# A change to a kernel

A Trainium2 kernel in raw Bass. Each change is traced through the code before it is run; then its result is given, and at the end why.

## The inputs

The reference program's inputs, by name, type and shape:

~~~text
L0_attn_a_x: float32 [2, 1024, 128]
L0_attn_a_lnq_s: float32 [128]
L0_attn_a_lnq_b: float32 [128]
L0_attn_a_Wq: float32 [128, 1024]
L0_attn_a_bq: float32 [1024]
L0_attn_a_lnk_s: float32 [128]
L0_attn_a_lnk_b: float32 [128]
L0_attn_a_Wk: float32 [128, 1024]
L0_attn_a_bk: float32 [1024]
L0_attn_a_lnv_s: float32 [128]
L0_attn_a_lnv_b: float32 [128]
L0_attn_a_Wv: float32 [128, 1024]
L0_attn_a_bv: float32 [1024]
L0_attn_a_Wo: float32 [1024, 128]
L0_attn_a_bo: float32 [128]
L0_attn_a_lnm_s: float32 [128]
L0_attn_a_lnm_b: float32 [128]
L0_attn_a_W1: float32 [128, 256]
L0_attn_a_b1: float32 [256]
L0_attn_a_W2: float32 [256, 128]
L0_attn_a_b2: float32 [128]
L0_attn_b_W_Q: float32 [16, 64, 128]
L0_attn_b_b_Q: float32 [16, 64]
L0_attn_b_W_K: float32 [16, 64, 128]
L0_attn_b_b_K: float32 [16, 64]
L0_attn_b_W_V: float32 [16, 64, 128]
L0_attn_b_b_V: float32 [16, 64]
L0_attn_b_W_O: float32 [16, 128, 64]
L0_attn_b_b_O: float32 [128]
L0_ffn_gate_w: float32 [128, 8]
L0_ffn_gate_b: float32 [8]
L0_ffn_w1: float32 [8, 128, 512]
L0_ffn_b1: float32 [8, 512]
L0_ffn_w2: float32 [8, 512, 128]
L0_ffn_b2: float32 [8, 128]
L0_ffn_ws1: float32 [128, 512]
L0_ffn_bs1: float32 [512]
L0_ffn_ws2: float32 [512, 128]
L0_ffn_bs2: float32 [128]
~~~

## The kernel

This version passes the check below. Parts that the changes do not touch are left out, as marked.

~~~python
from contextlib import ExitStack
import concourse.bass as bass
from concourse import mybir
F32 = mybir.dt.float32
F16 = mybir.dt.float16
U32 = mybir.dt.uint32
ALU = mybir.AluOpType
ACT = mybir.ActivationFunctionType
AX = mybir.AxisListType
P = 128
B, S, D = 2, 1024, 128
TOK = B * S
NT = TOK // P
NG = TOK // 512
H, HD = 16, 64
PAIRS = H // 2
NIT = PAIRS * B
KT = S // P
NC = S // 512
U = NC * KT
E, HID = 8, 512
NE = E + 1
HT = HID // P
WS = 64.0
EPS = 1e-5
MASK = -999.0
SCALE_A = float(D) ** -0.5
SCALE_B = float(HD) ** -0.5
QB, KB, KA, QA = range(4)
# ... lines 30 to 34 left out
def extras(u, first, last):
    out = []
    lead = 4 if first else 0
    if first and u < 4:
        out += [("N", i) for i in ((AHEAD,), (AHEAD + 1,), (AHEAD + 2,), (AHEAD + 3, AHEAD + 4))[u]]
    if not last:
        if u == lead:
            out.append(("Q", 0))
        if u == lead + 1:
            out.append(("K", 0))
# ... lines 45 to 57 stand in the diff
        done = sum(n for v, n in steps.items() if v < u)
# ... lines 59 to 75 stand in the diff
def at(n, value):
    return isinstance(n, int) and n == value
def ring_base(n, first):
    return PRO if first else n * R1 + (PRO + R0 - R1)
def build(nc, t, out):
    with ExitStack() as ctx:
        def sb(name, shape, dt):
            return ctx.enter_context(nc.sbuf_tensor(name, shape, dt))
        def sem(name):
            return ctx.enter_context(nc.semaphore(name))
        ps = ctx.enter_context(nc.psum_tensor("ps", [P, 8, 512], F32))
        x = sb("x", [P, NT, D], F32)
        xn = sb("xn", [P, NT, D], F32)
        xs = [sb(f"xs{v}", [P, 2, TOK], F16) for v in range(3)]
        xT32 = xs[1][:].rearrange("p a n -> p (a n)").bitcast(F32)
        wh = sb("wh", [P, 3, H * HD], F16)
        wl = sb("wl", [P, 3, H * HD], F16)
        wo = sb("wo", [P, PAIRS, D], F32)
        bqk = sb("bqk", [P, 2, PAIRS], F32)
        bv = sb("bv", [P, H * HD], F32)
        bo = sb("bo", [P, D], F32)
        w1h = sb("w1h", [P, NE, HID], F16)
        w1l = sb("w1l", [P, NE, HID], F16)
# ... lines 99 to 106 stand in the diff
        gb = sb("gb", [P, E], F32)
        ln_sb = sb("ln_sb", [P, 4, 2], F32)
        mw1 = sb("mw1", [P, 2 * D], F32)
        mw2 = sb("mw2", [P, 2, D], F32)
        mb1 = sb("mb1", [P, 2], F32)
        mb2 = sb("mb2", [P, D], F32)
# ... lines 113 to 126 stand in the diff
        mxp = sb("mxp", [P, KT, 2, 2], F32)
        mtmp = sb("mtmp", [P, NC, 4, 2], F32)
        mneg = sb("mneg", [P, NC, 2, 4], F16)
        mrow = sb("mrow", [8, NC, P], F16)
# ... lines 131 to 147 left out
        fb2 = f[0:2].rearrange("p a n -> p (a n)")[:, 0:NE * D]
        fb2h = pair[0:2].rearrange("p a n -> p (a n)")[:, 0:NE * D]
# ... lines 150 to 156 left out
        mx8 = gate_buffer(NT * E, NT, 8)
        eq = gate_buffer(2 * NT * E, 2, NT, E)
        comb = gate_buffer(4 * NT * E, E, NT)
        combs = gate_buffer(5 * NT * E, E, NT)
        pt_flat = pt[:].rearrange("p a b n -> p (a b n)")
        tmp_tok = pt_flat[:, 0:NT * D].rearrange("p (t d) -> p t d", t=NT)
        tmp_m = xs[2][:].rearrange("p a n -> p (a n)").bitcast(F32).rearrange("p (t d) -> p t d", t=NT)
        h1T = heads[1][:].rearrange("p a b n -> p (a b n)").bitcast(F32).rearrange("p (i n) -> p i n", i=2)
        h32 = pt_flat.rearrange("p (r n) -> p r n", r=8)
        hsplit = [heads[b][:].rearrange("p a b n -> p (a b n)")[:, 0:2 * HT * 512]
                  .rearrange("p (s i n) -> p s i n", s=2, i=HT) for b in range(2)]
        loads = {}
# ... lines 169 to 175 stand in the diff
        w_lo = sem("w_lo")
        small_hi = sem("small_high")
        small_lo = sem("small_low")
# ... lines 179 to 181 left out
        class Norm:
            STEPS = 14
            def __init__(self, name, src, dst, before, twice=None):
                self.src, self.dst, self.before, self.twice = src, dst, before, twice
# ... lines 186 to 196 left out
            def dve_stats(self, e, g):
                e.wait_ge(*self.before[g])
                for i in range(4 * g, 4 * g + 4):
                    nc.vector.bn_stats(st[:, i, :], self.src[:, i, :]).then_inc(self.stats, 1)
                e.wait_ge(self.stats, 9 * g + 4)
                for i in range(4 * g, 4 * g + 4):
                    nc.vector.bn_aggr(mv[:, i, :], st[:, i, :]).then_inc(self.stats, 1)
                e.wait_ge(self.stats, 9 * g + 8)
                r = slice(4 * g, 4 * g + 4)
                nc.vector.tensor_scalar(var[:, r], mv[:, r, 1], EPS, None, ALU.add).then_inc(self.stats, 1)
            def act_root(self, e, g):
                e.wait_ge(self.stats, 9 * g + 9)
                nc.scalar.activation(std[:, 4 * g:4 * g + 4], var[:, 4 * g:4 * g + 4], ACT.Sqrt).then_inc(self.root, 1)
            def dve_norm(self, e, g):
                e.wait_ge(self.root, g + 1)
                nc.vector.reciprocal(rstd[:, 4 * g:4 * g + 4], std[:, 4 * g:4 * g + 4]).then_inc(self.done, 1)
                e.wait_ge(self.done, 5 * g + 1)
                for i in range(4 * g, 4 * g + 4):
                    nc.vector.tensor_scalar(self.dst[:, i, :], self.src[:, i, :], mv[:, i, 0:1], rstd[:, i:i + 1],
                                            ALU.subtract, ALU.mult).then_inc(self.done, 1)
            def dve_stats2(self, e, g):
                r = slice(4 * g, 4 * g + 4)
                nc.vector.tensor_tensor(var2[:, r], mv[:, r, 1], rstd[:, r], ALU.mult).then_inc(self.var2, 1)
                e.wait_ge(self.var2, 3 * g + 1)
                nc.vector.tensor_tensor(var2[:, r], var2[:, r], rstd[:, r], ALU.mult).then_inc(self.var2, 1)
# ... lines 222 to 226 left out
            def dve_norm2(self, e, g):
# ... lines 228 to 231 left out
                for i in range(4 * g, 4 * g + 4):
                    nc.vector.tensor_scalar(self.twice[:, i, :], self.dst[:, i, :], rstd2[:, i:i + 1], None,
                                            ALU.mult).then_inc(self.done2, 1)
        class Turn:
# ... lines 236 to 261 left out
            def act(self, e, g):
                e.wait_ge(self.full, g + 1)
                for v, (scale, offset, out32, split) in enumerate(self.variants):
                    q = g * self.n + v
                    if split is not None:
                        nc.scalar.activation(split[:, 0, 512 * g:512 * g + 512], ps[:, self.banks[g], :], ACT.Identity,
                                             bias=offset, scale=scale).then_inc(self.hi, 1)
                    if out32 is None and q >= 4:
                        e.wait_ge(self.lo, q - 3)
                    nc.scalar.activation(self.out32(g, v), ps[:, self.banks[g], :], ACT.Identity,
                                         bias=offset, scale=scale).then_inc(self.f32, 1)
            def dve(self, e, g):
                for v, (_, _, _, split) in enumerate(self.variants):
# ... lines 275 to 278 left out
                    nc.vector.tensor_tensor(lo, self.out32(g, v), hi, ALU.subtract).then_inc(self.lo, 1)
        class Attention:
            def __init__(self, name, scale, masked, xq, xk, xv, y, turn, w_sem, wo_sem, rows, last_bank):
# ... lines 282 to 285 left out
                def s(what):
                    return sem(f"{name}_{what}")
# ... lines 288 to 300 left out
                self.max_rows = [s(f"max_rows{c}") for c in range(NC)]
                self.scores = s("scores")
                self.probs = s("probs")
# ... lines 304 to 309 stand in the diff
                self.y_added = s("y_added")
            def freed(self, use, n):
                kind, i = use
# ... lines 313 to 325 left out
            def slot(self, number, parity):
                k = 2 * ((number + parity) % 2)
                return ps[:, k:k + 2, :]
            def pe(self, e):
# ... lines 330 to 339 left out
                e.wait_ge(rows_ready, self.rows)
# ... lines 341 to 351 left out
            def pe_iteration(self, e, n, p, b, first, last):
# ... lines 353 to 356 left out
                for u in range(U):
                    c, kt = divmod(u, KT)
# ... lines 359 to 361 left out
                    if kt == 0 and c == 1:
                        e.wait_ge(self.max_rows[1], 32 * (n + 1))
                    for h in range(2):
                        if not (first and u == 0):
                            e.wait_ge(self.probs, 2 * U * n + 2 * u + h - 1)
                        self.pe_scores(e, b, h, c, kt)
# ... lines 368 to 374 stand in the diff
                        e.wait_ge(*self.freed(*chain[k]))
                        self.pe_use(e, use, n, p, b, k)
                        k += 1
                    if u > 0:
                        self.pe_pv(e, n, b, u - 1)
                    elif not first:
                        self.pe_pv(e, n - 1, 1 - b, U - 1)
            def pe_use(self, e, use, n, p, b, k):
                kind, i = use
                slot = self.ring_slot(n, b, k)
                p1, b1 = p + b if not at(n, -1) else 0, 1 - b
# ... lines 386 to 392 left out
                elif kind == "T":
                    e.wait_ge(self.mneg_ready, 2 * (n + 1) + 1 if i == 0 else 2 * n + 2)
                    nc.tensor.transpose(slot[0:8, 0, 0:64].bitcast(F16),
                                        mneg[:, i].rearrange("p h t -> p (h t)"), ident16[:]).then_inc(self.ring_full, 1)
# ... lines 397 to 413 left out
            def pe_v(self, e, p, b, slot):
                hi, lo = (w[:, 2, bass.ds(p * P, P)] for w in (wh, wl))
                for i in range(KT):
                    cols = slice(b * S + P * i, b * S + P * i + P)
                    o = slot[:, i // 4, P * (i % 4):P * (i % 4) + P]
                    nc.tensor.matmul(o, self.x3[2][:, 0, cols], hi, start=True, stop=False)
                    nc.tensor.matmul(o, self.x3[2][:, 0, cols], lo, start=False, stop=False)
                    last = nc.tensor.matmul(o, self.x3[2][:, 1, cols], hi, start=False, stop=True)
                last.then_inc(self.ring_full, 1)
            def pe_m(self, item, slot):
                i, half = divmod(item, 2)
                masked = self.masked and i == 0 and half == 1
                for h in range(2):
                    r = slice(HD * h, HD * h + HD)
                    last = nc.tensor.matmul(slot[:, h, :], pair[r, QH, P * i:P * i + P], pair[r, KH, 512 * half:512 * half + 512],
# ... lines 429 to 448 stand in the diff
                e.wait_ge(self.probs, 2 * U * n + 2 * u + 2)
                if u == 0:
                    e.wait_ge(self.v_ready, n + 1)
                if kt == 0 and not (at(n, 0) and c == 0):
                    e.wait_ge(self.o_copied, 2 * n + c)
                for h in range(2):
                    last = nc.tensor.matmul(ps[HD * h:HD * h + HD, 6, :], vb[b][:, kt, HD * h:HD * h + HD], pt[:, u % 4, h, :],
                                            start=(kt == 0), stop=(kt == KT - 1), skip_group_check=True)
# ... lines 457 to 468 stand in the diff
                for k in range(4):
                    last = nc.tensor.matmul(slot[:, 0, P * k:P * k + P], att[:, i, P * k:P * k + P],
                                            wo[:, p, :] if isinstance(p, int) else wo[:, bass.ds(p, 1), :].rearrange("p a n -> p (a n)"),
                                            start=True, stop=True)
                last.then_inc(self.ring_full, 1)
            def act_prologue(self, e):
                for k, use in enumerate(PROLOGUE):
                    self.act_use(e, use, -1, 0, 1, k, k)
            def act(self, e):
# ... lines 478 to 482 left out
                with e.Fori(0, NIT // 2 - 1) as j:
                    self.act_iteration(e, 2 * j + 1, j, 1, False, False)
# ... lines 485 to 490 stand in the diff
                    nc.scalar.activation(wh[:, i, :], self.raw_weights(i), ACT.Copy, scale=WS).then_inc(self.wsplit_hi, 1)
            def act_iteration(self, e, n, p, b, first, last):
                k, base = 0, ring_base(n, first)
# ... lines 494 to 500 stand in the diff
                        self.act_copy_o(e, n - 1, 1)
                    if u == KT:
# ... lines 503 to 508 stand in the diff
                    if u >= 4:
                        c, kt = divmod(u - 4, KT)
                        e.wait_ge(self.summed, 14 * n + 7 * c + max(kt, 1))
                    else:
                        e.wait_ge(self.summed, 14 * n - 14 + 7 + U // 2 - 4 + u)
                for h in range(2):
                    e.wait_ge(self.scores, 2 * U * n + 2 * u + h + 1)
                    nc.scalar.activation(pt[:, u % 4, h, :], ps[:, 4 + h, :], ACT.Exp,
                                         scale=self.scale).then_inc(self.probs, 1)
            def act_use(self, e, use, n, p, b, k, number):
                kind, _ = use
                if kind not in "QK":
                    return
                slot = self.ring_slot(n, b, k)
# ... lines 523 to 527 left out
                offset = bqk[:, which, p1:p1 + 1] if isinstance(p1, int) else bqk[:, which, bass.ds(p1, 1)]
# ... lines 529 to 533 left out
                nc.scalar.activation(hi.rearrange("p (a n) -> p a n", a=2), slot, ACT.Identity,
                                     bias=offset, scale=1.0 / WS).then_inc(self.hi_ready, 1)
                nc.scalar.activation(f[:, which, :].rearrange("p (a n) -> p a n", a=2), slot, ACT.Identity,
                                     bias=offset, scale=1.0 / WS).then_inc(self.f_ready, 1)
            def act_copy_o(self, e, n, c):
                e.wait_ge(self.pv, U * n + KT * c + KT)
# ... lines 540 to 543 left out
                nc.scalar.activation(ou[:, c, :], ps[:, 6, :], ACT.Copy).then_inc(self.o_copied, 1)
            def dve_weights(self, e):
                for i in range(3):
                    e.wait_ge(self.wsplit_hi, i + 1)
                    nc.vector.scalar_tensor_tensor(out=wl[:, i, :], in0=self.raw_weights(i), scalar=WS, in1=wh[:, i, :],
                                                   op0=ALU.mult, op1=ALU.subtract).then_inc(self.wsplit_lo, 1)
            def dve(self, e):
                for k, use in enumerate(PROLOGUE):
                    self.dve_use(e, use, -1, 0, 1, k, k)
                    if use == ("V", 0):
# ... lines 554 to 557 left out
                nc.vector.tensor_tensor(y[:], y[:], bo[:].rearrange("p (a n) -> p a n", a=1).broadcast_to([P, NT, D]),
                                        ALU.add).then_inc(self.y_init, 1)
                self.dve_iteration(e, 0, 0, 0, True, False)
                with e.Fori(0, NIT // 2 - 1) as j:
# ... lines 562 to 568 stand in the diff
                self.dve_add_y(e, NIT, 1, 1, self.last_y, NIT * R1 + (PRO + R0 - R1) - self.ahead + 1)
            ahead = R1 - len(ring_of(False, True))
            def raw_weights(self, i):
                return (acc[:, 0].rearrange("p h n -> p (h n)"), acc[:, 1].rearrange("p h n -> p (h n)"),
                        ou[:].rearrange("p c n -> p (c n)"))[i]
            def dve_iteration(self, e, n, p, b, first, last):
# ... lines 575 to 581 stand in the diff
                            continue
                        self.dve_use(e, use, n, p, b, k, base + k)
                        k += 1
                    if last and ("dve", u) in self.beside:
                        self.beside["dve", u](e)
            def dve_use(self, e, use, n, p, b, k, number):
                kind, i = use
                slot = self.ring_slot(n, b, k)
                if kind in "QK":
# ... lines 591 to 594 left out
                    nc.vector.tensor_tensor(lo, f[:, which, :], hi, ALU.subtract).then_inc(self.lo_ready, 1)
                    return
                e.wait_ge(self.ring_full, number + 1)
                if kind == "V":
                    b1, p1 = 1 - b, (p + b if not at(n, -1) else 0)
                    if not at(n, -1) and not at(n, 0):
                        e.wait_ge(self.pv, U * n)
                    offset = bv[:, p1 * P:p1 * P + P] if isinstance(p1, int) else bv[:, bass.ds(p1 * P, P)]
                    nc.vector.scalar_tensor_tensor(
                        out=vb[b1][:], in0=slot.rearrange("p a (t n) -> p (a t) n", n=P), scalar=1.0 / WS,
                        in1=offset.rearrange("p (a n) -> p a n", a=1).broadcast_to([P, KT, P]),
                        op0=ALU.mult, op1=ALU.add).then_inc(self.v_ready, 1)
                elif kind in "MN":
                    m = n + 1 if kind == "M" else n
                    t_, half = divmod(i, 2)
                    nc.vector.tensor_reduce(mxp[:, t_, :, half], slot, AX.X, ALU.max).then_inc(self.max_ready, 1)
                    if t_ % 4 == 3 and half == 1:
# ... lines 612 to 616 left out
                        nc.vector.tensor_scalar(mneg[:, c].rearrange("p h t -> p t h"), mtmp[:, c], -1.0, None,
                                                ALU.mult).then_inc(self.mneg_ready, 1)
                elif kind == "T":
# ... lines 620 to 622 left out
                    nc.vector.tensor_copy(mrow[:, i, :], slot[0:8, 0, 0:64].bitcast(F16)).then_inc(self.mrow_ready, 1)
                elif kind == "Y":
                    self.dve_add_y(e, n, i, b if i == 0 else 1 - b, slot, None)
            def dve_normalise(self, e, n, i, piece):
                chunk = 2 * n if i == 0 else 2 * n - 1
                if piece == 0:
                    e.wait_ge(self.sums, chunk + 1)
                cols = slice(P * piece, P * piece + P)
                nc.vector.reciprocal(att[:, i, cols], ps[:, 7, cols]).then_inc(self.rec_ready, 1)
                if piece == 3:
                    e.wait_ge(self.rec_ready, 4 * chunk + 4)
                    e.wait_ge(self.o_copied, chunk + 1)
                    nc.vector.tensor_tensor(att[:, i, :], ou[:, i, :], att[:, i, :], ALU.mult).then_inc(self.att_ready, 1)
            def dve_add_y(self, e, n, i, b, slot, full):
# ... lines 637 to 643 left out
                first = b * KT + 4 * i
# ... lines 645 to 653 left out
            def pool_iteration(self, e, n):
                for c in range(NC):
                    if not at(n, 0):
                        e.wait_ge(self.sums, 2 * (n - 1) + c + 1)
                    for kt in range(1, KT):
                        u = KT * c + kt
                        e.wait_ge(self.probs, 2 * U * n + 2 * u + 2)
                        one = pt[:, (u - 1) % 4] if kt == 1 else acc[:, c]
                        if kt > 1:
                            e.wait_ge(self.summed, 14 * n + 7 * c + kt - 1)
                        nc.gpsimd.tensor_tensor(acc[:, c], one, pt[:, u % 4], ALU.add).then_inc(self.summed, 1)
            def sp(self, e):
# ... lines 666 to 677 left out
            def sp_assemble(self, e, m, b):
                e.wait_ge(self.lo_ready, 2 * m + 2)
                for h in range(2):
                    r = slice(HD * h, HD * h + HD)
                    for dst, src in ((heads[b][0:HD, h, QB:KA + 1, :], pair[r, QH:KH + 1, :]),
                                     (heads[b][HD:P, h, KA:QA + 1, :], pair[r, KH:QL + 1, :]),
                                     (heads[b][0:HD, h, QA, :], pair[r, QH, :])):
                        e.dma_start(dst, src).then_inc(self.assembled, 16)
# ... lines 686 to 690 left out
        class Mlp:
# ... lines 692 to 699 left out
            def pe_up(self, e, g):
                if g == 0:
                    e.wait_ge(loads["mlp"], 16 * 4)
                e.wait_ge(self.turn.f32, g + 1)
                for i in range(2):
                    k = 2 * g + i
                    if k == 0:
                        e.wait_ge(self.attn.probs, 2 * U * NIT)
                    elif k == 1:
                        e.wait_ge(self.attn.o_copied, 2 * NIT)
# ... lines 710 to 727 left out
            def dve_b2(self, e):
                e.wait_ge(loads["mlp"], 16 * 4)
                nc.vector.tensor_tensor(x[:], x[:], mb2[:].rearrange("p (a n) -> p a n", a=1).broadcast_to([P, NT, D]),
                                        ALU.add).then_inc(self.x_b2, 1)
            def dve_h(self, e, g):
                e.wait_ge(self.x_b2, 1)
                e.wait_ge(self.attn.y_added, 2 * NIT - 3 + g)
# ... lines 735 to 742 left out
        class Moe:
            def __init__(self, name, turn):
                self.turn = turn
                def s(what):
                    return sem(f"{name}_{what}")
# ... lines 748 to 772 left out
            def pe(self, e, after):
                self.pe_down(e, 0, 2)
                e.wait_ge(*self.turn.ready(NG - 1))
# ... lines 776 to 790 left out
            def pe_up(self, e, ex, c, start):
                for i in range(HT):
# ... lines 793 to 801 left out
                    nc.tensor.matmul(ps[:, i, :], lo, xs[0][:, 0, cols], start=False, stop=True).then_inc(self.up, 1)
            def pe_down(self, e, ex, c):
# ... lines 804 to 808 left out
                for i in range(4):
                    o = ps[:, 4 + c % 2, P * i:P * i + P]
                    cols = slice(P * i, P * i + P)
                    for q in range(HT):
                        if isinstance(ex, int):
                            hi, lo = (w[:, ex, P * q:P * q + P] for w in (w2h, w2l))
                        else:
                            hi, lo = (w[:].rearrange("p e n -> p (e n)")[:, bass.ds(ex * HID + P * q, P)] for w in (w2h, w2l))
                        nc.tensor.matmul(o, hs[:, 0, q, cols], hi, start=(q == 0), stop=False)
# ... lines 818 to 840 stand in the diff
                else:
                    e.wait_ge(self.gelu, 16 * ex)
                    nc.scalar.copy(spare[:, 3:4], spare[:, 0:1])
                    src = fb1[:, ex, :] if isinstance(ex, int) else \
                        fb1[:].rearrange("p e n -> p (e n)")[:, bass.ds(ex * HT, HT)]
                    nc.scalar.copy(now_b1[:], src).then_inc(self.b1_ready, 1)
                e.wait_ge(self.b1_ready, ex + 1)
            def act_chunk(self, e, ex, c, high=False):
                for i in range(HT):
                    k = 4 * c + i
                    if not (at(ex, 0) and k < 8):
                        e.wait_ge(self.lo, 16 * ex + k - 7)
                    e.wait_ge(self.up, 16 * ex + k + 1)
                    if high:
                        if i == 0:
                            e.wait_ge(self.down, 4 * ex + c - 1)
                        nc.scalar.activation(hsplit[c % 2][:, 0, i, :], ps[:, i, :], ACT.Gelu, bias=now_b1[:, i:i + 1],
                                             scale=1.0 / WS).then_inc(self.last_hi, 1)
                    nc.scalar.activation(h32[:, k % 8, :], ps[:, i, :], ACT.Gelu, bias=now_b1[:, i:i + 1], scale=1.0 / WS)\
                        .then_inc(self.gelu, 1)
            def dve(self, e, between, after):
                self.dve_combine(e, 0, 1)
                self.dve_split(e, 0, 3, False)
                self.dve_combine(e, 0, 2)
# ... lines 865 to 873 stand in the diff
                        self.dve_split(e, NE - 1, c + 1, False)
                    self.dve_combine(e, NE - 1, c)
                    after(c)
            def x_ready(self, g):
                return self.combined, 4 * (self.NK - NG + g + 1)
            def dve_gate(self, e):
                g = self.gate
                e.wait_ge(self.logits, 1)
                nc.vector.scalar_tensor_tensor(out=lg[:], in0=ps[:, 6, 0:NT * E].rearrange("p (t e) -> p t e", t=NT),
                                               scalar=1.0 / WS,
                                               in1=gb[:].rearrange("p (a e) -> p a e", a=1).broadcast_to([P, NT, E]),
                                               op0=ALU.mult, op1=ALU.add).then_inc(g, 1)
# ... lines 886 to 888 left out
                e.wait_ge(g, self.G_MAX)
                for i in range(NT):
                    nc.vector.max_index(ix8[:, i, :], mx8[:, i, :], lg[:, i, :]).then_inc(g, 1)
# ... lines 892 to 897 stand in the diff
                e.wait_ge(g, n + 1)
                nc.vector.reciprocal(g1[:], gden[:]).then_inc(g, 1)
                e.wait_ge(g, n + 2)
                nc.vector.tensor_tensor(g2[:], ge[:], g1[:], ALU.mult).then_inc(g, 1)
                e.wait_ge(g, n + 3)
                io = iota[:].rearrange("p (a e) -> p a e", a=1).broadcast_to([P, NT, E])
                for k in range(2):
                    nc.vector.tensor_tensor(eq[:, k], io, ixf[:, :, k:k + 1].broadcast_to([P, NT, E]), ALU.is_equal).then_inc(g, 1)
                e.wait_ge(g, n + 5)
                for k, w in enumerate((g1, g2)):
                    nc.vector.tensor_tensor(eq[:, k], eq[:, k], w[:].rearrange("p (t a) -> p t a", a=1).broadcast_to([P, NT, E]),
                                            ALU.mult).then_inc(g, 1)
# ... lines 910 to 912 left out
                nc.vector.tensor_scalar(combs[:], comb[:], 1.0 / WS, None, ALU.mult).then_inc(g, 1)
# ... lines 914 to 918 left out
            def dve_split(self, e, ex, c, start):
# ... lines 920 to 922 left out
                for i in range(HT):
# ... lines 924 to 931 left out
                    nc.vector.tensor_tensor(hs[:, 1, i, :], src, hs[:, 0, i, :], ALU.subtract).then_inc(self.lo, 1)
            def dve_combine(self, e, ex, c):
# ... lines 934 to 937 left out
                for i in range(4):
# ... lines 939 to 945 left out
                    nc.vector.scalar_tensor_tensor(out=x[:, tile, :], in0=ps[:, 4 + c % 2, P * i:P * i + P], scalar=w,
                                                   in1=x[:, tile, :], op0=ALU.mult, op1=ALU.add).then_inc(self.combined, 1)
# ... lines 948 to 953 left out
        mlp = Mlp(turn_m, attn_a)
# ... lines 955 to 958 left out
        norm_b = Norm("b", x, xn, [moe1.x_ready(g) for g in range(NG)])
# ... lines 960 to 967 left out
        def act_expert_weights(e, ex):
            e.wait_ge(staged[ex % 3], 32 * (ex // 3 + 1))
            nc.scalar.activation(w1h[:, ex, :], stage[:, ex % 3, 0:HID], ACT.Copy, scale=WS).then_inc(w_hi, 1)
            nc.scalar.activation(w2h[:, ex, :], stage[:, ex % 3, HID:2 * HID], ACT.Copy, scale=WS).then_inc(w_hi, 1)
        def dve_expert_weights(e, ex):
            for i, (hi, lo) in enumerate(((w1h, w1l), (w2h, w2l))):
                e.wait_ge(w_hi, 2 * ex + i + 1)
                nc.vector.scalar_tensor_tensor(out=lo[:, ex, :], in0=stage[:, ex % 3, HID * i:HID * i + HID], scalar=WS,
                                               in1=hi[:, ex, :], op0=ALU.mult, op1=ALU.subtract).then_inc(w_lo, 1)
        def act_small_weights(e):
            e.wait_ge(loads["gate"], 16 * 2)
            e.wait_ge(loads["ffn"], 16 * 3)
            nc.scalar.activation(gwh[:], gw[:], ACT.Copy, scale=WS).then_inc(small_hi, 1)
            nc.scalar.activation(fb2h, fb2, ACT.Copy, scale=WS).then_inc(small_hi, 1)
        def dve_small_weights(e):
            e.wait_ge(small_hi, 2)
            nc.vector.scalar_tensor_tensor(out=gwl[:], in0=gw[:], scalar=WS, in1=gwh[:], op0=ALU.mult, op1=ALU.subtract)\
# ... lines 985 to 991 stand in the diff
            attn_a.beside["act", u] = lambda e, ex=ex: act_expert_weights(e, ex)
            attn_a.beside["dve", u] = lambda e, ex=ex: dve_expert_weights(e, ex)
        attn_a.beside["act", 15] = act_small_weights
        attn_a.beside["dve", 15] = dve_small_weights
        attn_a.beside["dve", 6] = mlp.dve_b2
        for attn, norm in ((attn_a, norm_m), (attn_b, norm_f2)):
            attn.beside["dve", 10] = lambda e, norm=norm: [norm.dve_stats(e, g) for g in range(2)]
            attn.beside["act", 11] = lambda e, norm=norm: [norm.act_root(e, g) for g in range(2)]
            attn.beside["dve", 11] = lambda e, norm=norm: [norm.dve_norm(e, g) for g in range(2)]
# ... lines 1001 to 1007 left out
        def load_expert(e, ex):
            w1, w2 = (t["fw1"][ex - 1], t["fw2"][ex - 1]) if ex > 0 else (t["fws1"], t["fws2"])
            e.dma_start(stage[:, ex % 3, 0:HID], w1).then_inc(staged[ex % 3], 16)
            e.dma_start(stage[:, ex % 3, HID:2 * HID].rearrange("p (i n) -> p i n", i=HT),
# ... lines 1012 to 1014 left out
        def _(sp):
            for g in range(NG):
# ... lines 1017 to 1025 stand in the diff
            sp.dma_start(gb[:], t["gb"].partition_broadcast(P)).then_inc(loads["gate"], 16)
            sp.dma_start(fb1[:], t["fb1"]).then_inc(loads["ffn"], 16)
            sp.dma_start(mw1[:], t["mw1"]).then_inc(loads["mlp"], 16)
            sp.dma_start(mw2[:], t["mw2"].rearrange("(i p) n -> p i n", p=P)).then_inc(loads["mlp"], 16)
            sp.dma_start(mb1[:], t["mb1"]).then_inc(loads["mlp"], 16)
            sp.dma_start(mb2[:], t["mb2"].partition_broadcast(P)).then_inc(loads["mlp"], 16)
            attn_a.sp(sp)
            for r in range(2):
                sp.dma_start(fb2[r:r + 1, :], t["fb2"]).then_inc(loads["ffn"], 16)
            for ex in range(3, NE):
                sp.wait_ge(w_lo, 2 * (ex - 2))
                load_expert(sp, ex)
            sp.wait_ge(attn_a.y_added, Attention.Y_DONE)
            load_attention(sp, "b", loads["wb"], loads["wob"])
            attn_b.sp(sp)
            for g in range(NG):
                sp.wait_ge(*moe2.x_ready(g))
                sp.dma_start(out.rearrange("b (t p) d -> p (b t) d", p=P)[:, 4 * g:4 * g + 4, :],
                             x[:, 4 * g:4 * g + 4, :]).then_inc(stored, 16)
            sp.wait_ge(stored, 16 * NG)
        @block.gpsimd
        def _(pool):
            nc.gpsimd.memset(ones[:], 1.0).then_inc(const_ready, 1)
# ... lines 1049 to 1051 left out
            nc.gpsimd.memset(ones16[:], 1.0).then_inc(const_ready, 1)
            pool.wait_ge(const_ready, 3)
            for b in range(B):
                nc.gpsimd.memset(heads[b][HD:HD + 1, :, KB, :], 1.0).then_inc(rows_ready, 1)
# ... lines 1056 to 1058 left out
            for b in range(B):
                nc.gpsimd.memset(heads[b][HD:HD + 1, :, KB, :], 1.0).then_inc(rows_ready, 1)
                pool.wait_ge(rows_ready, B + b + 1)
            attn_b.pool(pool)
        @block.scalar
        def _(act):
# ... lines 1065 to 1072 left out
            act.wait_ge(loads["const"], 16 * 5)
# ... lines 1074 to 1091 left out
            norm_f1.act_root(act, 2)
            norm_f1.act_root(act, 3)
            turn_f1.act(act, 2)
            act.wait_ge(loads["ffn"], 16 * 3)
            moe1.act_offsets(act, 0)
            moe1.act_chunk(act, 0, 0)
            turn_f1.act(act, 3)
            moe1.act_chunk(act, 0, 1)
            moe1.act_chunk(act, 0, 2)
            def after(c):
# ... lines 1102 to 1110 stand in the diff
            turn_f2.act(act, 1)
            norm_f2.act_root(act, 2)
            act.wait_ge(attn_b.summed, 14 * NIT - 2)
            moe2.act_offsets(act, 0)
            moe2.act_chunk(act, 0, 0)
            turn_f2.act(act, 2)
            act.wait_ge(attn_b.summed, 14 * NIT)
            moe2.act_chunk(act, 0, 1)
            norm_f2.act_root(act, 3)
            moe2.act_chunk(act, 0, 2)
# ... lines 1121 to 1123 left out
        def _(dve):
# ... lines 1125 to 1152 left out
            for g in (2, 3):
                mlp.dve_down(dve, g)
                norm_f1.dve_stats(dve, g)
            turn_f1.dve(dve, 1)
            norm_f1.dve_norm(dve, 2)
            norm_f1.dve_norm(dve, 3)
            turn_f1.dve(dve, 2)
            moe1.dve_split(dve, 0, 0, True)
            turn_f1.dve(dve, 3)
            moe1.dve_split(dve, 0, 1, False)
# ... lines 1163 to 1174 stand in the diff
            turn_f2.dve(dve, 0)
            turn_f2.dve(dve, 1)
            norm_f2.dve_norm(dve, 2)
# ... lines 1178 to 1181 left out
            norm_f2.dve_stats(dve, 3)
            moe2.dve_split(dve, 0, 1, False)
            norm_f2.dve_norm(dve, 3)
            moe2.dve_combine(dve, 0, 0)
            moe2.dve_split(dve, 0, 2, False)
            turn_f2.dve(dve, 3)
            moe2.dve(dve, nothing, nothing)
        @block.tensor
# ... lines 1190 to 1195 stand in the diff
            turn_m.pe(pe, 0)
            turn_m.pe(pe, 1)
            attn_a.pe_last_sums(pe)
            mlp.pe_up(pe, 0)
            mlp.pe_up(pe, 1)
            turn_m.pe(pe, 2)
            attn_a.pe_last_y(pe)
            mlp.pe_up(pe, 2)
            mlp.pe_down(pe, 0)
            mlp.pe_down(pe, 1)
# ... lines 1206 to 1211 left out
            pe.wait_ge(w_lo, 2 * NE)
            pe.wait_ge(turn_f1.lo, 1)
            pe.wait_ge(mlp.x_ready, NG)
# ... lines 1215 to 1223 left out
            def after(c):
                if c >= 2:
                    turn_b.pe(pe, c - 2)
# ... lines 1227 to 1231 left out
            pe.wait_ge(attn_b.y_added, 2 * NIT - 1)
# ... lines 1233 to 1244 left out
def kernel(**inputs):
    import numpy as np
    import concourse.bacc as _bacc
    from concourse import mybir as _mybir
    from concourse.bass_utils import run_bass_kernel_spmd as _run
# ... lines 1250 to 1261 stand in the diff
        "bva": a["attn_a_bv"], "woa": a["attn_a_Wo"], "boa": a["attn_a_bo"],
        "wb": np.stack([a[f"attn_b_W_{k}"].transpose(2, 0, 1).reshape(128, 1024) for k in "QKV"]),
        "bqkb": np.stack([cols(a[f"attn_b_b_{k}"], 8) for k in "QK"], 1),
        "bvb": a["attn_b_b_V"].reshape(-1), "wob": a["attn_b_W_O"].transpose(0, 2, 1).reshape(1024, 128),
# ... lines 1266 to 1269 left out
        "fb1": np.concatenate([cols(a["ffn_bs1"], 1, 4), cols(a["ffn_b1"], 8, 4)], 1),
        "fb2": np.concatenate([a["ffn_bs2"][None], a["ffn_b2"]]).reshape(1, -1),
# ... lines 1272 to 1282 left out
~~~

## The check

Each version is built for the chip and then run in the instruction-level simulator with its race detector on. The run must end, and the outputs must be finite and agree with the reference within bounds. A version can fail by a data race, a semaphore race, a deadlock, NaN or inf, wrong values, a read of memory that it has not written, or a refusal by the build. The simulator fills memory that was never written with NaN and refuses most reads of bytes that still belong to an earlier tile. The race detector takes semaphore waits and drains, with what follows from them, as order. Queue order serves between TensorE's matmuls and transposes, except in the row-tile case below; on another engine it does not order a compute instruction's write after an earlier compute instruction's read, whatever the distance. It also counts as data races, when nothing orders them, two engines on one PSUM bank and 32-partition quadrant, reads included; two matmuls from different row tiles of one tiling mode into one bank and quadrant; and two Pool instructions in which different Q7 cores both read or both write the same 16 partitions, the cores being counted from each operand's start partition. A wait on an engine's compute instruction covers its earlier compute instructions. Most reads of SBUF or PSUM bytes last written under another tensor's name are refused, padding included.

## Change 1, to the kernel above

~~~diff
--- before.py
+++ after.py
@@ -45,13 +45,17 @@
         if u == lead + 2:
             out.append(("V", 0))
     if not first:
-        if u == 2:
+        if u == 1:
+            out.append(("H", 1))
+        if u == 3:
             out.append(("L", 1))
         if u == 7:
             out.append(("Y", 1))
     if u == (5 if first else 3):
         out.append(("T", 1))
-    if u == 10:
+    if u == 9:
+        out.append(("H", 0))
+    if u == 11:
         out.append(("L", 0))
     if not last:
         steps = M_STEPS_FIRST if first else M_STEPS
@@ -59,17 +63,17 @@
         out += [("M", done + i) for i in range(steps.get(u, 0))]
         if u == (13 if first else 10):
             out.append(("T", 0))
-    if 2 <= u < 6 and not first:
-        out.append(("R", 4 + u - 2))
-    if 10 <= u < 14:
-        out.append(("R", u - 10))
+    if 3 <= u < 7 and not first:
+        out.append(("R", 4 + u - 3))
+    if 11 <= u < 15:
+        out.append(("R", u - 11))
     if u == U - 1:
         out.append(("Y", 0))
     return out
 PROLOGUE = [("Q", 0), ("K", 0)] + [("M", i) for i in range(NM // 2)] + [("T", 0), ("V", 0)] + \
     [("M", i) for i in range(NM // 2, AHEAD)]
 def ring_of(first, last):
-    return [x for u in range(U) for x in extras(u, first, last) if x[0] not in "LR"]
+    return [x for u in range(U) for x in extras(u, first, last) if x[0] not in "HLR"]
 PRO = len(PROLOGUE)
 R0 = len(ring_of(True, False))
 R1 = len(ring_of(False, False))
@@ -99,8 +103,8 @@
         w2h = sb("w2h", [P, NE, HT * D], F16)
         w2l = sb("w2l", [P, NE, HT * D], F16)
         stage = sb("stage", [P, 3, 2 * HID], F32)
+        fb2s = stage[0:2, 0, :].bitcast(F16)[:, 0:NE * D]
         fb1 = sb("fb1", [P, NE, HT], F32)
-        fb2s = sb("fb2s", [2, NE * D], F16)
         gw = sb("gw", [P, E], F32)
         gwh = sb("gwh", [P, E], F16)
         gwl = sb("gwl", [P, E], F16)
@@ -113,14 +117,15 @@
         ident = sb("ident", [P, P], F32)
         ident16 = sb("ident16", [P, P], F16)
         ones = sb("ones", [P, P], F32)
-        ones16 = sb("ones16", [2, P], F16)
-        mrows = sb("mrows", [1, 2, P], F32)
+        ones16 = sb("ones16", [P, P], F16)
+        mfirst = sb("mfirst", [1, P], F16)
         iota = sb("iota", [P, E], F32)
         pair = sb("pair", [P, 4, S], F16)
         heads = [sb(f"heads{b}", [P, 2, 4, S], F16) for b in range(2)]
         vb = [sb(f"vb{b}", [P, KT, P], F32) for b in range(2)]
         pt = sb("pt", [P, 4, 2, 512], F32)
         acc = sb("acc", [P, NC, 2, 512], F32)
+        accs = sb("accs", [P, 2, 2, 512], F16)
         f = sb("f", [P, 2, S], F32)
         ou = sb("ou", [P, NC, 512], F32)
         att = sb("att", [P, NC, 512], F32)
@@ -169,7 +174,7 @@
         def load_sem(name):
             loads[name] = sem("ld_" + name)
             return loads[name]
-        for name in ("x0", "x1", "x2", "x3", "const", "ln", "wa", "woa", "mlp", "ffn", "gate", "wb", "wob"):
+        for name in ("mask", "x0", "x1", "x2", "x3", "const", "ln", "wa", "woa", "mlp", "ffn", "gate", "wb", "wob"):
             load_sem(name)
         staged = [sem(f"staged{i}") for i in range(3)]
         w_hi = sem("w_hi")
@@ -304,6 +309,8 @@
                 self.pv = s("pv")
                 self.summed = s("summed")
                 self.o_copied = s("o_copied")
+                self.acc_hi = s("acc_high")
+                self.acc_lo = s("acc_low")
                 self.sums = s("sums")
                 self.rec_ready = s("rec_ready")
                 self.att_ready = s("att_ready")
@@ -368,7 +375,7 @@
                     for use in extras(u, first, last):
                         if use[0] == "L":
                             self.pe_sums(e, n, use[1])
-                        if use[0] in "LR":
+                        if use[0] in "HLR":
                             continue
                         if first and use == ("Q", 0):
                             e.wait_ge(*self.turn.ready(3))
@@ -429,20 +436,17 @@
                                             start=True, stop=True)
                 if masked:
                     for h in range(2):
-                        last = nc.tensor.matmul(slot[:, h, 511:512], mrows[0:1, 0, :], ones[0:1, 0:1], start=False, stop=True,
+                        last = nc.tensor.matmul(slot[:, h, 511:512], mfirst[:], ones16[0:1, 0:1], start=False, stop=True,
                                                 skip_group_check=True)
                 last.then_inc(self.ring_full, 1)
             def pe_scores(self, e, b, h, c, kt):
                 hb = heads[b]
                 keys, queries = slice(P * kt, P * kt + P), slice(512 * c, 512 * c + 512)
                 o = ps[:, 4 + h, :]
-                masked = self.masked and c == 0 and kt == KT - 1
+                rows = HD + 3 if self.masked else HD + 1
                 nc.tensor.matmul(o, hb[:, h, KA, keys], hb[:, h, QA, queries], start=True, stop=False)
-                last = nc.tensor.matmul(o, hb[0:HD + 1, h, KB, keys], hb[0:HD + 1, h, QB, queries],
+                last = nc.tensor.matmul(o, hb[0:rows, h, KB, keys], hb[0:rows, h, QB, queries],
                                         start=False, stop=True)
-                if masked:
-                    last = nc.tensor.matmul(o[:, 0:1], mrows[0:1, 1, :], ones[0:1, 0:1], start=False, stop=True,
-                                            skip_group_check=True)
                 last.then_inc(self.scores, 1)
             def pe_pv(self, e, n, b, u):
                 c, kt = divmod(u, KT)
@@ -457,12 +461,13 @@
                 last.then_inc(self.pv, 1)
             def pe_sums(self, e, n, i):
                 chunk = 2 * n if i == 0 else 2 * n - 1
-                e.wait_ge(self.summed, 7 * chunk + 7)
+                e.wait_ge(self.acc_lo, chunk + 1)
                 if not (at(n, 0) and i == 0):
                     e.wait_ge(self.rec_ready, 4 * chunk)
-                for h in range(2):
-                    last = nc.tensor.matmul(ps[HD * h:HD * h + HD, 7, :], ones[:, 0:HD], acc[:, i, h, :],
-                                            start=True, stop=True, skip_group_check=True)
+                for half in range(2):
+                    for h in range(2):
+                        last = nc.tensor.matmul(ps[HD * h:HD * h + HD, 7, :], ones16[:, 0:HD], accs[:, half, h, :],
+                                                start=(half == 0), stop=(half == 1), skip_group_check=True)
                 last.then_inc(self.sums, 1)
             def pe_y(self, e, n, i, slot, p):
                 e.wait_ge(self.att_ready, 2 * n + 1 if i == 0 else 2 * n)
@@ -485,6 +490,7 @@
                     self.act_iteration(e, 2 * j + 2, j + 1, 0, False, False)
                 self.act_iteration(e, NIT - 1, PAIRS - 1, 1, False, True)
                 self.act_copy_o(e, NIT - 1, 1)
+                self.act_split_sums(e, NIT, 1)
             def act_weights(self, e):
                 e.wait_ge(self.w_sem, 16 * 5)
                 for i in range(3):
@@ -494,7 +500,9 @@
                 for u in range(U):
                     self.act_exp(e, n, u, first)
                     for use in extras(u, first, last):
-                        if use[0] not in "LR":
+                        if use[0] == "H":
+                            self.act_split_sums(e, n, use[1])
+                        if use[0] not in "HLR":
                             self.act_use(e, use, n, p, b, k, base + k)
                             k += 1
                     if u == 0 and not first:
@@ -503,6 +511,12 @@
                         self.act_copy_o(e, n, 0)
                     if last and ("act", u) in self.beside:
                         self.beside["act", u](e)
+            def act_split_sums(self, e, n, i):
+                chunk = 2 * n if i == 0 else 2 * n - 1
+                e.wait_ge(self.summed, 7 * chunk + 7)
+                if not (at(n, 0) and i == 0):
+                    e.wait_ge(self.sums, chunk)
+                nc.scalar.activation(accs[:, 0], acc[:, i], ACT.Copy).then_inc(self.acc_hi, 1)
             def act_exp(self, e, n, u, first):
                 if not (first and u < 4):
                     e.wait_ge(self.pv, U * n + u - 3)
@@ -562,7 +576,12 @@
                     self.dve_iteration(e, 2 * j + 1, j, 1, False, False)
                     self.dve_iteration(e, 2 * j + 2, j + 1, 0, False, False)
                 self.dve_iteration(e, NIT - 1, PAIRS - 1, 1, False, True)
+            def dve_split_sums(self, e, n, i):
+                chunk = 2 * n if i == 0 else 2 * n - 1
+                e.wait_ge(self.acc_hi, chunk + 1)
+                nc.vector.tensor_tensor(accs[:, 1], acc[:, i], accs[:, 0], ALU.subtract).then_inc(self.acc_lo, 1)
             def dve_last_normalise(self, e):
+                self.dve_split_sums(e, NIT, 1)
                 for piece in range(4):
                     self.dve_normalise(e, NIT, 1, piece)
             def dve_last_y(self, e):
@@ -575,7 +594,9 @@
                 k, base = 0, ring_base(n, first)
                 for u in range(U):
                     for use in extras(u, first, last):
-                        if use[0] == "L":
+                        if use[0] in "HL":
+                            if use[0] == "L":
+                                self.dve_split_sums(e, n, use[1])
                             continue
                         if use[0] == "R":
                             self.dve_normalise(e, n, *divmod(use[1], 4))
@@ -818,23 +839,29 @@
                         nc.tensor.matmul(o, hs[:, 0, q, cols], lo, start=False, stop=False)
                         nc.tensor.matmul(o, hs[:, 1, q, cols], hi, start=False, stop=False)
                     offset = fb2s[:, ex * D:ex * D + D] if isinstance(ex, int) else fb2s[:, bass.ds(ex * D, D)]
-                    last = nc.tensor.matmul(o, ones16[:], offset, start=False, stop=True)
+                    last = nc.tensor.matmul(o, ones16[0:2, :], offset, start=False, stop=True)
                 last.then_inc(self.down, 1)
             def act_gate(self, e):
                 e.wait_ge(self.gate, self.G_D)
                 nc.scalar.activation(ge[:], gd[:], ACT.Exp).then_inc(self.gexp, 1)
             def act(self, e, between, after):
                 self.act_chunk(e, 0, 3)
+                self.act_offsets(e, 1)
+                self.act_chunk(e, 1, 0)
                 self.act_gate(e)
+                with e.Fori(1, NE - 2) as ex:
+                    self.act_rest(e, ex)
                 between()
-                with e.Fori(1, NE - 1) as ex:
-                    self.act_offsets(e, ex)
-                    for c in range(NG):
-                        self.act_chunk(e, ex, c)
-                self.act_offsets(e, NE - 1)
-                for c in range(NG):
+                self.act_rest(e, NE - 2)
+                after(0)
+                for c in range(1, NG):
                     self.act_chunk(e, NE - 1, c, True)
                     after(c)
+            def act_rest(self, e, ex):
+                for c in range(1, NG):
+                    self.act_chunk(e, ex, c)
+                self.act_offsets(e, ex + 1)
+                self.act_chunk(e, ex + 1, 0, at(ex, NE - 2))
             def act_offsets(self, e, ex):
                 if at(ex, 0):
                     nc.scalar.copy(now_b1[:], fb1[:, 0, :]).then_inc(self.b1_ready, 1)
@@ -865,9 +892,10 @@
                 self.dve_gate(e)
                 self.dve_split(e, 1, 0, False)
                 self.dve_combine(e, 0, 3)
-                between()
+                self.dve_gate_weights(e)
                 with e.Fori(1, NE - 2) as ex:
                     self.dve_expert(e, ex)
+                between()
                 self.dve_expert(e, NE - 2)
                 for c in range(NG):
                     if c < 3:
@@ -892,6 +920,8 @@
                 e.wait_ge(g, self.G_IDX)
                 nc.vector.tensor_copy(ixf[:], ix8[:, :, 0:2]).then_inc(g, 1)
                 nc.vector.tensor_tensor(gd[:], mx8[:, :, 1], mx8[:, :, 0], ALU.subtract).then_inc(g, 1)
+            def dve_gate_weights(self, e):
+                g = self.gate
                 e.wait_ge(self.gexp, 1)
                 n = self.G_D
                 nc.vector.tensor_scalar(gden[:], ge[:], 1.0, None, ALU.add).then_inc(g, 1)
@@ -985,7 +1015,7 @@
                 .then_inc(small_lo, 1)
             nc.vector.tensor_scalar(fb2h, fb2h, ident[0:2, 1:2], None, ALU.mult).then_inc(small_hi, 1)
             e.wait_ge(small_hi, 3)
-            nc.vector.scalar_tensor_tensor(out=fb2s[:], in0=fb2, scalar=WS, in1=fb2h, op0=ALU.mult, op1=ALU.subtract)\
+            nc.vector.scalar_tensor_tensor(out=fb2s, in0=fb2, scalar=WS, in1=fb2h, op0=ALU.mult, op1=ALU.subtract)\
                 .then_inc(small_lo, 1)
         WEIGHT_STEP = {0: 0, 1: 1, 2: 2, 7: 3, 8: 4, 9: 5, 12: 6, 13: 7, 14: 8}
         for u, ex in WEIGHT_STEP.items():
@@ -1017,9 +1047,11 @@
                 sp.dma_start(x[:, 4 * g:4 * g + 4, :],
                              t["x"].rearrange("b (t p) d -> p (b t) d", p=P)[:, 4 * g:4 * g + 4, :]).then_inc(loads[f"x{g}"], 16)
                 if g == 1:
-                    for dst, name in ((ident, "ident"), (ident16, "ident16"), (mrows, "mrows"), (iota, "iota"), (ln_sb, "ln_sb")):
+                    for dst, name in ((ident, "ident"), (ident16, "ident16"), (mfirst, "mfirst"), (iota, "iota"), (ln_sb, "ln_sb")):
                         sp.dma_start(dst[:], t[name]).then_inc(loads["const"], 16)
             load_attention(sp, "a", loads["wa"], loads["woa"])
+            for b in range(B):
+                sp.dma_start(heads[b][HD + 1:HD + 3, :, QB:KB + 1, :], t["mrows"]).then_inc(loads["mask"], 16)
             for ex in range(3):
                 load_expert(sp, ex)
             sp.dma_start(gw[:], t["gw"]).then_inc(loads["gate"], 16)
@@ -1102,9 +1134,9 @@
                 if c >= 2:
                     norm_b.act_root(act, c - 2)
             moe1.act(act, lambda: attn_b.act_weights(act), after)
-            norm_b.act_root(act, 2)
             turn_b.act(act, 0)
             turn_b.act(act, 1)
+            norm_b.act_root(act, 2)
             norm_b.act_root(act, 3)
             attn_b.act(act)
             turn_f2.act(act, 0)
@@ -1163,12 +1195,15 @@
             moe1.dve_combine(dve, 0, 0)
             moe1.dve_split(dve, 0, 2, False)
             def after(c):
-                norm_b.dve_stats(dve, c)
-                if c >= 1:
-                    norm_b.dve_norm(dve, c - 1)
+                if c < 3:
+                    norm_b.dve_stats(dve, c)
+                    if c >= 1:
+                        norm_b.dve_norm(dve, c - 1)
             moe1.dve(dve, lambda: attn_b.dve_weights(dve), after)
             turn_b.dve(dve, 0)
             turn_b.dve(dve, 1)
+            norm_b.dve_stats(dve, 3)
+            norm_b.dve_norm(dve, 2)
             norm_b.dve_norm(dve, 3)
             attn_b.dve(dve)
             norm_f2.dve_stats(dve, 2)
@@ -1190,6 +1225,7 @@
         def _(pe):
             pe.wait_ge(loads["const"], 16 * 5)
             pe.wait_ge(const_ready, 3)
+            pe.wait_ge(loads["mask"], 16 * B)
             turn_a.pe(pe, 0)
             turn_a.pe(pe, 1)
             attn_a.pe(pe)
@@ -1250,12 +1286,17 @@
     a = {k.removeprefix("L0_"): np.asarray(v) for k, v in inputs.items()}
     def cols(v, *shape):
         return np.ascontiguousarray(np.moveaxis(v.reshape(*shape, 128), -1, 0))
-    last, first = np.zeros(128, np.float32), np.zeros(128, np.float32)
-    first[0] = last[127] = MASK * float(D) ** 0.5
+    mask = MASK * float(D) ** 0.5
+    mrows = np.zeros((2, 2, 2, S), np.float16)
+    mrows[:, :, 0, 0] = 1.0
+    mrows[0, :, 1, S - 1] = mask
+    mrows[1, :, 1, S - 1] = mask - float(np.float16(mask))
+    first = np.zeros((1, 128), np.float16)
+    first[0, 0] = mask
     arrays = {
         "x": a["attn_a_x"],
         "ident": np.eye(128, dtype=np.float32), "ident16": np.eye(128, dtype=np.float16),
-        "mrows": np.stack([first, last])[None], "iota": np.tile(np.arange(E, dtype=np.float32), (128, 1)),
+        "mrows": mrows, "mfirst": first, "iota": np.tile(np.arange(E, dtype=np.float32), (128, 1)),
         "ln_sb": np.stack([np.stack([a[f"attn_a_ln{k}_{p}"] for p in "sb"], -1) for k in "qkvm"], 1),
         "wa": np.stack([a[f"attn_a_W{k}"] for k in "qkv"]),
         "bqka": np.stack([cols(a[f"attn_a_b{k}"], 8) for k in "qk"], 1),
~~~

### Trace

1. The hunks in order.
- `extras`: new "H" items at u=1 and 9; "L" at 3 and 11; "R" at 3..6 and 11..14. `ring_of` filters "HLR".
- `fb2s` becomes a view of `stage[0:2, 0, :]`; `ones16` grows to [P, P]; `mrows` becomes DRAM only; `mfirst` and `accs` are new.
- Semaphores `mask`, `acc_hi` and `acc_lo` are new.
- `pe_m` and `pe_scores` take the mask by fp16 rows, and K becomes 67 rows. `pe_sums` reads `accs` in four matmuls into bank 7.
- ACT and DVE get split functions, each called once more after the last iteration.
- MoE: ACT chunk (1,0) comes before the gate, `act_rest` is new, `between` moves behind the loop, and `dve_gate_weights` is split off.
- SP loads the mask rows and PE waits for them. The norm_b steps 2 and 3 move behind the first turn_b groups.

2. Space, since growth is +4096 (accs) +256 (mfirst) -2304 (fb2s) -1024 (mrows) = +1024 bytes. Printed tensors per partition: x, xn 16384; xs 24576; wh, wl 12288; wo 4096; bqk, bv, bo 4672; w1h to w2l 36864; stage 12288; fb1, gw, gwh, gwl, gb, ln_sb 272; mw1, mw2, mb1, mb2 2568; ident, ident16, ones, ones16, mfirst, iota 1824; pair 8192; heads 32768; vb 8192; pt 16384; acc 8192; accs 4096; f 8192; ou, att 8192; mxp, mtmp, mneg, mrow 736. The sum is 210776. The limit is about 208 KiB, so about 2,050 bytes remain for the small tensors on lines 131 to 147, which are left out. Statistics (st 384, mv 128, six of 64) and gate scalars come to about 1.4 to 1.9 KB. It fits by that estimate, with a small margin.

3. `fb2s` in slot 0. Size: 4096 bytes hold 2048 fp16, and 1152 are used. Slot 0 serves experts 0, 3 and 6; expert 6 is split at u=12 and the small weights at u=15. Does the DVE write race with DVE's own read of `stage[:, 0]` for expert 6? Queue order does not serve. `e.wait_ge(small_hi, 3)` stands before the write, and the third increment is DVE's own `tensor_scalar(fb2h...)`, issued after that read, so the wait covers it. ACT's read is covered by `w_hi`. SP loads nothing into slot 0 after expert 6 (7 goes to 1, 8 to 2). The base of `gate_buffer` is left out; nothing printed puts it in slot 0.

4. Mask rows. DMA writes partitions 65 and 66 of QB and KB, shape (2, 2, 2, S) on both sides. `sp_assemble` writes 0:64 of QB..KA and of QA, and 64:128 of KA..QA, so it never touches them. The Pool memset writes partition 64 of KB only. The product adds mask plus its fp16 remainder at query 0, key 1023: mask is about -11302, high part -11304, remainder near 1.6, all finite. The former matmul used `o[:, 0:1]` with row 127 of key tile 7, the same element. K of 65 and 67 both exceed 64, so the row tile is the same. PE waits `loads["mask"]` for 16 * B, two DMAs of 16. MoE's `hsplit` overwrites heads later, but the unmasked form reads only HD + 1 rows. Which attention is masked stands on a left-out line; `SCALE_A` and the factor sqrt(D) agree only with attention a.

5. `pe_m`: `mfirst[:]` is [1, 128] fp16 and `ones16[0:1, 0:1]` is fp16; partition 0, K=1 as before. The const count stays five DMAs. `ones16` is filled whole by Pool before `const_ready` reaches 3.

6. Does accs have an ordering hole? Chunk 0 (n=0): ACT waits summed 7, writes `accs[:, 0]`, acc_hi=1; DVE waits 1, writes `accs[:, 1]`, acc_lo=1; PE waits 1, sums=1. Chunk 1 (n=1, u=1): ACT waits summed 14 and sums 1. DVE's write follows acc_hi 2, hence also sums 1. Middle, n=5, i=0: chunk 10, summed 77, sums 10. Last: n=16, chunk 31, summed 224, sums 31. Pool rewrites `acc[:, c]` only after sums 2(n-1)+c+1, which follows acc_lo and so both reads. Every edge is waited for.

7. Bank 7: the order is half 0 h0, half 0 h1, half 1 h0, half 1 h1. The heads write partitions 0-63 and 64-127, different quadrants. The Trainium skill's PSUM page clears bits by bank and written quadrant, so h1's start leaves h0's bits. PE waits `rec_ready` 4*chunk: at u=3 it needs 8n-4, reached at u=14 of n-1; at u=11 it needs 8n, reached at u=6.

8. Could the iteration deadlock? ACT at u=1 waits summed 14n, which Pool reaches from probs of n-1 and sums 2n-2 (PE u=11 of n-1). ACT u=12 waits summed 14n+8, needing sums 2n from PE u=3, which needs acc_hi from ACT u=1. At u=9 ACT waits 14n+7 from probs up to u=7. "R" ends at 6 before Y at 7, and at 14 before Y at 15. No cycle there. The ring list is unchanged.

9. The tail. PE's `pe_last_sums` now needs DVE to reach `dve_last_normalise`. PE runs turns 0 and 1 before it. The DVE lines before that call are left out; an `mlp.dve_h(3)` ahead of it would hang. In attention b the printed DVE order has turns 0 and 1 and norm 2 first, and the calls to the last functions are not printed. ACT's final split stands at the end of `act`, before the turns, and needs only summed 224 and sums 31.

10. MoE order. ACT chunk (1,0) waits lo up to 16+3-7=12, split (0,2), which DVE does before the gate. DVE split (1,0) waits for that gelu, and ACT no longer sits in the gate first. `act_gate` waits G_D, reached in `dve_gate`; `gexp` is waited for in `dve_gate_weights`, before expert 1's combine. Combine (0,3) is for the shared expert, like (0,0) to (0,2), which ran before any gate values.

11. Loop: `Fori(1, 7)` gives `act_rest` 1..6, ending in chunk (7,0). DVE expert 6 splits (7,0), then both reach `between`. `act_rest(7)` does (7,1..3), offsets 8, chunk (8,0) with `at(7, 7)` true. No chunk is lost or doubled. `now_b1` is rewritten after gelu 16*ex.

12. norm_b: DVE does stats 0, 1, 2 and norms 0, 1 in `after`; roots 0 and 1 come at ACT c=2 and 3. Chunk (8,3) waits down 34, which needs split (8,1), done earlier. Then turn_b 0 and 1, stats 3, norm 2 (root 3 from ACT `act_root(2)`), norm 3. ACT's order matches, and turn_b 0 and 1 need only norms 0 and 1. PE's groups 2 and 3 belong to attention b, after both norms.

13. Weighing. No printed line gives a fault. The riskiest new access is DVE's write to `fb2s` over `stage`, closed by `e.wait_ge(small_hi, 3)`; accs is closed by `e.wait_ge(self.sums, chunk)`. What remains open is the space margin and the unseen DVE order before the last normalise. The forecast is a pass.

Verdict before the run: it passes the check (chance of passing: 80 in 100).

### Result

The version passed the check.

## Why change 1 passed

A near version deadlocked:

~~~text
DeadlockException: Deadlock detected!
simulate(): machine quiescent with 45 timeline(s) still parked — deadlock:
  core 0 I-1661: parked on SemWait { wait: SyncWait { sync_type: semaphore, id: 188, ant_name: Some("moe1_low"), wait_mode: sem_ge_reg, wait_value: None, wait_reg: Some("Activation_tmp_1608") }, receive_overhead_ns: 4 }
  core 0 I-187: parked on SemWait { wait: SyncWait { sync_type: semaphore, id: 204, ant_name: Some("attn_b_lo_ready"), wait_mode: sem_ge_imm, wait_value: Some(2), wait_reg: None }, receive_overhead_ns: 0 }
[cut]
~~~

From that version to this one:

~~~diff
--- before.py
+++ after.py
@@ -894,7 +894,7 @@
                 self.dve_combine(e, 0, 3)
                 self.dve_gate_weights(e)
-                between()
                 with e.Fori(1, NE - 2) as ex:
                     self.dve_expert(e, ex)
+                between()
                 self.dve_expert(e, NE - 2)
                 for c in range(NG):
~~~

The riskiest point is where `between()` stands in each engine's queue. ACT now runs `with e.Fori(1, NE - 2) as ex:` over `act_rest` and only then `between()`, which holds `act_weights`. DVE's `between()` is `dve_weights`, which waits on `wsplit_hi`, an increment that ACT makes in its own `between()`. The line that keeps it right is DVE's `between()` placed after its loop, so that both engines meet there with expert 6 behind them.

In the near version DVE called `between()` before the loop. By then it had split all of expert 0 and chunk (1,0), so `lo` stood at 20. In `act_rest(1)`, chunks 1 and 2 wait for at most 20. The first step of chunk 3 has k = 12 and waits for 16 + 12 - 7 = 21. Only DVE's split of (1,1), inside the loop, gives that. ACT therefore parks on `moe1_low`. DVE likely parks on `wsplit_hi`, though its line is not in the printed part. The wait in the message is `sem_ge_reg` with `Activation_tmp_1608`, which fits ACT's loop. The parked wait on `attn_b_lo_ready` for 2 fits attention b never starting. The rule comes from the code and the message.

On a chip. No chip run of this version is shown, and a pass in the simulator leaves that open.

The trace in hindsight. The forecast was right. Step 11 decided it: experts 1 to 6 on ACT and DVE, "then both reach `between`". It did not trace what an earlier `between()` would block, and the body of `dve_expert` is not printed, so its claim that expert 6 splits (7,0) rested on an inference.

Step 8 is false in one place: "sums 2n-2 (PE u=11 of n-1)". Chunk 2(n-1)-1 = 2n-3 gives sums 2n-2 at u=3 of n-1; u=11 gives 2n-1. The cycle stays absent.

Step 2's total of 210776 recounts correctly, but the rest was an estimate. The pass settles that space, the DVE order left open in step 9 and the base of `gate_buffer` in step 3 cause no failure in this check.

To carry over. When a callback that hands work from one engine to another is moved across a loop on one engine, check its place on the partner too: compute the first loop wait that needs the partner's loop body, and see whether the partner can reach it before its own callback blocks.
